# A change to a kernel

A Trainium2 kernel in raw Bass. Each change is traced through the code before it is run; then its result is given, and at the end why.

## The inputs

The reference program's inputs, by name, type and shape:

~~~text
x: float32 [6250, 512]
src: int32 [100000]
dst: int32 [100000]
node_vec1: float32 [6250, 1]
L0_gnn_W1: float32 [512, 8]
L0_gnn_b1: float32 [8]
L0_gnn_gamma: float32 [8]
L0_gnn_beta: float32 [8]
L0_gnn_W2: float32 [8, 512]
L0_gnn_b2: float32 [512]
L0_ffn_w_gate: float32 [1408, 512]
L0_ffn_w_up: float32 [1408, 512]
L0_ffn_w_down: float32 [512, 1408]
L1_gnn_alpha: float32 []
L1_gnn_W: float32 [512, 512]
L1_gnn_b: float32 [512]
L1_ffn_switch_w: float32 [16, 512]
L1_ffn_switch_b: float32 [16]
L1_ffn_expert_w: float32 [16, 512, 512]
L1_ffn_expert_b: float32 [16, 512]
~~~

## The kernel

This version passes the check below. Parts that the changes do not touch are left out, as marked.

~~~python
import concourse.bass as bass
from concourse import mybir
from contextlib import ExitStack
F32 = mybir.dt.float32
F32R = mybir.dt.float32r
BF16 = mybir.dt.bfloat16
F16 = mybir.dt.float16
I32 = mybir.dt.int32
I16 = mybir.dt.int16
U32 = mybir.dt.uint32
ALU = mybir.AluOpType
ACT = mybir.ActivationFunctionType
AX = mybir.AxisListType.X
ds = bass.ds
P = 128
N = 6250
D = 512
DK = D // P
NT = -(-N // P)
# ... lines 20 to 22 left out
EB = 7
EP = 112
C = EB * EP
U = 20
COLS = 4
V = 8
VS = 4
CU = -(-C // U)
CV = C // V
CX = C + U - 1
BY_U = -(-(1 << 16) // U)
assert all(n * BY_U >> 16 == n // U for n in range(C + 2 * U))
Q = 7
CQ = C // Q
BY_Q = -(-(1 << 16) // Q)
assert CQ * Q == C and all(n * BY_Q >> 16 == n // Q for n in range(C))
BY_T = -(-(1 << 17) // NT)
# ... lines 40 to 47 stand in the diff
LC = 6
OUTSIDE = -2.0 ** 122
HT = -(-NT // 2)
assert 4 * M * P <= E and 4 * M % V == 0 and M % MB == 0 and 4 * MB == U
assert (HT - 1) * -OUTSIDE < 2.0 ** 127
MC = 10
assert 4 * MC % V == 0 and MC <= M
CN = CQ + NT + 1
DX = max(CX, CN * Q)
RING = 4
# ... lines 58 to 62 left out
H = 8
H3 = 3 * H
HX = 32
F = 1408
FB = F // P
NX = 16
CAP = int(1.2 * N / NX)
ET = -(-CAP // P)
XW = D + 4
FIRST = 64
# ... lines 73 to 76 left out
class Steps:
    def __init__(self, eng, sem):
        self.eng, self.sem, self.n, self.i, self.per = eng, sem, 0, None, 0
    def body(self, i, per, first=0):
        self.i, self.per, self.start, self.k = i - first, per, self.n, 0
# ... lines 82 to 84 left out
    def step(self, ins):
        ins.then_inc(self.sem, 1)
        if self.i is None:
            self.n += 1
            self.eng.wait_ge(self.sem, self.n)
        else:
            self.k += 1
            self.eng.wait_ge(self.sem, self.i * self.per + (self.start + self.k))
def bc(ap, shape):
    return ap.to_broadcast(list(shape))
def wait_alone(eng, sem, value, fence):
    eng.wait_ge(sem, value)
    eng.sem_inc(fence, 1)
def gather_units(nc, pool, table, srcT, msg, landed, msg_ready, first=0):
    def arrived(u):
        pool.wait_ge(landed[u % 2], ((u - first) // 2 + 1) * V * 16)
        pool.sem_inc(msg_ready, V // VS)
# ... lines 102 to 108 left out
UNITS = 1024
def tally(eng, name):
    register = eng.alloc_register(name)
    eng.reg_mov(register, 0)
    return register
def built(nc, eng, register):
    return nc.s_assert_within(eng.snap(register), 0, NT * (CU + 1), skip_runtime_bounds_check_because="counts the units of the tiles")
def tile_range(eng, ranges, t):
    both = eng.value_load(ranges[0:1, ds(t, 1)], min_val=UNITS, max_val=(CU + 1) * UNITS + C - 1)
    return both % UNITS, both // UNITS
def chunk_at(nc, first, b, k, size):
    at = nc.s_assert_within(first + b * U + k, 0, CX - size, skip_runtime_bounds_check_because=
                            "first + units * U <= CX, as block A computes the ranges")
    return ds(at, size)
def build_unit(nc, dve, c0, units, units_done, dstT, first, numbers, rel, onehot, msg, rest, mstage, split, related, ready, used, msg_ready):
    with dve.Fori(0, units) as b:
        n = built(nc, dve, units_done)
        dve.wait_ge(msg_ready, (c0 + (U + VS - 1)) // VS + b * (U // VS))
        dve.wait_ge(used, n + 1)
        at = chunk_at(nc, c0, b, 0, U)
        hi, mid, lo = (mstage[:, :, j * H:(j + 1) * H] for j in range(3))
        nc.vector.tensor_copy(hi, msg[:, at, :]).then_inc(split, 1)
        dve.wait_ge(split, n * 3 + 1)
        nc.vector.tensor_tensor(rest[:], msg[:, at, :], hi, ALU.subtract).then_inc(split, 1)
        dve.wait_ge(split, n * 3 + 2)
        nc.vector.tensor_copy(mid, rest[:]).then_inc(split, 1)
        dve.wait_ge(split, n * 3 + 3)
        nc.vector.tensor_tensor(lo, rest[:], mid, ALU.subtract)
        nc.vector.tensor_scalar(rel, dstT[:, at], first, None, ALU.subtract).then_inc(related, 1)
        dve.wait_ge(related, n + 1)
        full = (P, U // 2, P, 2)
        nc.vector.tensor_tensor(onehot, bc(numbers.unsqueeze(1), full), bc(rel.rearrange("p (g j) -> p g j", j=2).unsqueeze(2), full),
# ... lines 141 to 178 stand in the diff
    for j in range(COLS):
        nc.tensor.matmul(acc[j * HX:(j + 1) * HX, :], own if j == 0 else zerob[:], identb[:], start=True, stop=False)
    with pe.Fori(0, units):
        n = built(nc, pe, units_done)
        pe.reg_mov(units_done, n + 1)
        pe.wait_ge(ready, n + 1)
        for k in range(U):
            j = k % COLS
            last = nc.tensor.matmul(acc[j * HX:j * HX + H3, :], mstage[:, k, :], onehot[:, k // 2, :, k % 2], start=False, stop=False)
        last.then_inc(used, 1)
    for j in range(COLS):
        last = nc.tensor.matmul(acc[j * HX:(j + 1) * HX, :], zerob[:], identb[:], start=False, stop=True)
    return last
GROUPS = ((0, 1, 2, 3), (4, 5, 6))
def groups(loop, part):
# ... lines 194 to 201 left out
    ahead = {(0, 1): [(part.sums, 0)], (1, 2): [(part.build, 1)], (4, 2): [(part.sums, 3)]} | {
# ... lines 203 to 264 left out
        self.gate, self.up, self.low, self.down = gate, up, low, down
        self.prepare = prepare
        self.build, self.sums, self.layer1 = build, sums, layer1
# ... lines 268 to 270 left out
def program(nc, x, src, dst, node_vec, W1, b1, gamma, beta, W2, b2, w_gate, w_up, w_down,
            alpha, Wg, bg, switch_w, switch_b, expert_w, expert_b, out):
    with ExitStack() as whole:
        def sb(ctx, name, shape, dt):
            return ctx.enter_context(nc.sbuf_tensor(name, shape, dt))
# ... lines 276 to 287 left out
        whole.enter_context(nc.allow_non_contiguous_dma(reason="small vectors and tables"))
        extremes = dram("extremes", (2, C), F32)
        lo_rows = dram("lo_rows", (C, P), BF16)
        hi_rows = dram("hi_rows", (C, P), BF16)
        lasts = dram("lasts", (1, NT), F32)
# ... lines 293 to 299 left out
        identb = sb(whole, "identb", [P, P], BF16)
        iota = sb(whole, "iota", [P, P], F32)
        srcT = sb(whole, "srcT", [P, C], I32)
        dstT = sb(whole, "dstT", [P, DX], I16)
# ... lines 304 to 307 left out
        units = sb(whole, "units", [1, CN], I32)
        counts = sb(whole, "counts", [1, NT], I32)
        zerob = sb(whole, "zerob", [P, HX], BF16)
# ... lines 311 to 313 left out
        firsts = sb(convs, "firsts", [P, NT], F32)
# ... lines 315 to 319 left out
        x_in = [[sem(f"a_x_in{j}_{k}") for k in range(G)] for j in range(2)]
        with ExitStack() as ctx:
# ... lines 322 to 371 left out
            def _(sp):
                full = (EP - 1) * EB * P
# ... lines 374 to 378 left out
                for lst, em, done in lists:
                    sp.dma_start(em[EA:EP - 1, :], lst[EA * EB * P:full].rearrange("(p c) -> p c", p=EP - 1 - EA)).then_inc(s[done], 16)
                    sp.dma_start(em[EP - 1:EP, 0:E - full], lst[full:E].rearrange("(p c) -> p c", p=1)).then_inc(s[done], 16)
# ... lines 382 to 393 left out
                sp.dma_start(extremes.rearrange("m (p b) -> p m b", p=EP), mm[:]).then_inc(s["ext_out"], 16)
                sp.wait_ge(s["ranges"], 1)
                sp.dma_start(lasts, row[0:1, 0, :]).then_inc(s["ext_out"], 16)
# ... lines 397 to 405 left out
            def _(pool):
# ... lines 407 to 421 left out
                nc.gpsimd.memset(dstT[:, C:DX], FAR).then_inc(s["const"], 1)
                nc.gpsimd.iota(number[:], [[1, P], [0, 2]], base=0, channel_multiplier=0,
                               allow_small_or_imprecise_dtypes=True).then_inc(s["numbers"], 1)
            @block.vector
            def _(dve):
# ... lines 427 to 451 left out
                def histogram(i, m):
# ... lines 453 to 456 left out
                    nc.vector.tensor_tensor(ol[:, n % HB], bc(number[:].unsqueeze(1), (P, HP, P, 2)), bc(lo_pairs, (P, HP, P, 2)),
                                            ALU.is_equal).then_inc(s["ol"], 1)
                    nc.vector.tensor_tensor(oh[:, n % HB], bc(number[:, 0:NT].unsqueeze(1), (P, HP, NT, 2)), bc(hi_pairs, (P, HP, NT, 2)),
                                            ALU.is_equal).then_inc(s["oh"], 1)
# ... lines 461 to 465 left out
                def spans():
                    full = (EP, EB, NT)
                    tiles = bc(iota[0:EP, 0:NT].unsqueeze(1), full)
# ... lines 469 to 475 left out
                def span_rows():
                    dve.wait_ge(s["span_ps"], 1)
                    nc.vector.tensor_reduce(spanr[:], pL[0][0:2 * NT, 0:EP], AX, ALU.max).then_inc(s["spanr"], 1)
# ... lines 479 to 494 left out
                def source_rows():
# ... lines 496 to 498 left out
                    nc.vector.scalar_tensor_tensor(src_f[:], row_i[:], float(NT), hi_i[:], ALU.mult, ALU.add).then_inc(s["lists_f"], 1)
# ... lines 500 to 521 left out
                dve.wait_ge(s["numbers"], 1)
# ... lines 523 to 556 left out
            def _(act):
# ... lines 558 to 565 left out
                for i in range(G):
# ... lines 567 to 569 left out
                    for k in range(G):
# ... lines 571 to 574 left out
                        nc.scalar.copy(xT[:, T % 2, :], pT[T % 2][:]).then_inc(s["xT"], 1)
# ... lines 576 to 582 left out
                    nc.scalar.copy(h1[:, i * G:(i + 1) * G, :].rearrange("p a b -> p (a b)"), hidden_at(i)).then_inc(s["h_used"], 1)
# ... lines 584 to 586 left out
            def _(pe):
# ... lines 588 to 644 left out
                nc.tensor.matmul(pD[:, 0:NT], identb[:], zeros[:], start=False, stop=True).then_inc(s["hist"], 1)
        ffn = whole.enter_context(ExitStack())
        wgu_hi = sb(ffn, "wgu_hi", [P, 2 * FB, DK, P], F32R)
        wgu_lo = sb(ffn, "wgu_lo", [P, 2 * FB, DK // 2, P], F32R)
        wscale = sb(ffn, "wscale", [P, 2 * FB, DK // 2], F32)
        onehot = sb(ffn, "onehot", [P, U, P], BF16)
        mstage = sb(ffn, "mstage", [P, U, H3], BF16)
# ... lines 652 to 658 stand in the diff
        hi_in = [sem(f"b_hi_in{j}") for j in range(LB)]
        landed = [sem(f"b_landed{h}") for h in range(2)]
        with ExitStack() as ctx:
            msg = sb(ctx, "msg_b", [P, CX, H3], BF16)
            sc = sb(ctx, "sc", [P, 3, FB], F32)
            vec = sb(ctx, "vec", [P, 3, H], F32)
            agg = sb(ctx, "agg", [P, NT, H], F32)
# ... lines 666 to 671 left out
            picked = sb(ctx, "picked", [P, 2, U, H], F32)
            prest = sb(ctx, "prest", [P, U, H], F32)
# ... lines 674 to 676 left out
            far = sb(ctx, "far", [P, 4 * P], BF16)
            lo8 = sb(ctx, "lo8", [P, LB, 4 * P], BF16)
            hi8 = sb(ctx, "hi8", [HT, LB, 4 * P], BF16)
            los = sb(ctx, "los", [P, AHEAD, 2, 4 * P], BF16)
            beside = sb(ctx, "beside", [P, AHEAD, 4 * P], BF16)
            outside = sb(ctx, "outside", [P, H, HT], BF16)
# ... lines 683 to 688 stand in the diff
            wdraw = sb(weights, "wdraw", [P, FB, P], F32)
            wdq = sb(weights, "wdq", [P, FB, P], F32)
            under_q = sb(weights, "under_q", [P, FB, P], F32)
            wdT = sb(weights, "wdT", [P, 2, FB, P], F32R)
# ... lines 693 to 701 stand in the diff
            pairs = [o[:].rearrange("p u n -> p (u n)").rearrange("p (g n j) -> p g n j", n=P, j=2) for o in onehots]
            block = ctx.enter_context(nc.Block())
            def piece_at(g, back):
                g -= back
                if g < 0:
                    return None, 0
                if g < MW * 2 * FB:
                    return ("wide", g // MW) if g % MW == 0 else (None, 0)
                i, r = divmod(g - (MW * 2 * FB + 1), MD)
                return ("down", i) if r == 0 and 0 <= i < DK else (None, 0)
            assert MW * 2 * FB + 1 + MD * (DK - 1) + 5 < M
            @block.sync
            def _(sp):
                def low(g):
                    if g >= LB:
                        sp.wait_ge(s["evens"], g - LB + 1)
                        sp.wait_ge(s["odds"], g - LB + 1)
                        sp.wait_ge(s["besides"], g - LB + 1)
                    sp.dma_start(lo8[:, g % LB, :], lo_rows[g * 4:g * 4 + 4, :].rearrange("c q -> (c q)").partition_broadcast(P)).then_inc(lo_in[g % LB], 16)
                    sp.dma_start(hi8[:, g % LB, :], hi_rows[g * 4:g * 4 + 4, :].rearrange("c q -> (c q)").partition_broadcast(HT)).then_inc(hi_in[g % LB], 16)
# ... lines 722 to 726 left out
                def down(i):
                    if i > 0:
                        sp.wait_ge(s["d_wq"], i)
                    sp.dma_start(wdraw[:].rearrange("p a b -> p (a b)"), w_down[i * P:(i + 1) * P, :]).then_inc(wd_in, 16)
                def keep(i):
                    sp.wait_ge(s["d_lo"], (i + 1) * 3)
                    for j in range(2):
                        sp.dma_start(wd_rows[:, :, j, i * P:(i + 1) * P].rearrange("b f o -> f b o"),
                                     wdT[:, j, :, :].bitcast(F32)).then_inc(s["d_out"], 16)
                for g in range(LB):
                    low(g)
                wide(0)
                wide(1)
# ... lines 740 to 745 stand in the diff
                    for back in (0, 5):
                        kind, i = piece_at(g, back)
                        if back == 0 and kind == "wide" and i + 2 < 2 * FB:
                            wide(i + 2)
                        if back == 0 and kind == "down" and i + 1 < DK:
                            down(i + 1)
                        if back == 5 and kind == "down":
# ... lines 753 to 760 stand in the diff
            @block.gpsimd
            def _(pool):
                nc.gpsimd.memset(lanes[:, 2:3], 1.0).then_inc(s["lanes"], 1)
                nc.gpsimd.iota(lanes[:, 0:2], [[-P, 2]], base=0, channel_multiplier=-1, allow_small_or_imprecise_dtypes=True).then_inc(s["lanes"], 1)
                nc.gpsimd.memset(beside[:], 0.0).then_inc(s["lanes"], 1)
                nc.gpsimd.iota(lanes[:, 3:4], [[0, 1]], base=P, channel_multiplier=1, allow_small_or_imprecise_dtypes=True).then_inc(s["lanes"], 1)
                nc.gpsimd.memset(outside[:], 0.0).then_inc(s["blanked"], 1)
                pool.wait_ge(s["blanked"], 1)
                nc.gpsimd.affine_select(out=outside[:], in_=outside[:], compare_op=ALU.not_equal, fill=OUTSIDE, base=0,
                                        pattern=[[0, H], [1, HT]], channel_multiplier=-1).then_inc(s["numbers"], 1)
                nc.gpsimd.iota(numbers, [[1, P], [0, 2]], base=0, channel_multiplier=0, allow_small_or_imprecise_dtypes=True).then_inc(s["numbers"], 1)
                nc.gpsimd.iota(number[:], [[1, CN]], base=0, channel_multiplier=0, allow_small_or_imprecise_dtypes=True).then_inc(s["numbered"], 1)
                nc.gpsimd.memset(msg[:, C:CX, :], 0.0).then_inc(s["tail"], 1)
                pool.wait_ge(s["tail"], 1)
                gather_units(nc, pool, hid1_rows, srcT, msg, landed, s["msg"], 4 * M // V)
                pool.sem_inc(s["msg"], U // VS)
            @block.vector
            def _(dve):
                own = Steps(dve, s["dve"])
                def quantize(w, q, n):
                    full = (P, n, P)
# ... lines 782 to 787 left out
                def wide(q):
                    j, at = q % 2, q // 2 + q % 2 * FB
# ... lines 790 to 799 left out
                def wide_rest(q):
                    j, at = q % 2, q // 2 + q % 2 * FB
                    dve.wait_ge(s["hi"], q + 1)
                    nc.vector.tensor_tensor(wgu_lo[:, at], pW[:, j].rearrange("p (e b) c -> p e b c", b=2)[:, :, 1, :],
                                            wgu_hi[:, at].rearrange("p (e b) c -> p e b c", b=2)[:, :, 1, :].bitcast(F32),
                                            ALU.subtract).then_inc(s["lo_done"], 1)
                def down(i):
                    dve.wait_ge(wd_in, (i + 1) * 16)
                    quantize(wdraw[:], [wdq[:], under_q[:]], FB)
                    nc.vector.tensor_tensor(wdq[:], wdq[:], bc(sc[:, 0, 0:FB].unsqueeze(2), (P, FB, P)), ALU.mult).then_inc(s["d_wq"], 1)
                    dve.wait_ge(s["d_wq"], i + 1)
                def down_rest(i, m):
                    g = slice(4 * m, min(4 * m + 4, FB))
                    dve.wait_ge(s["d_hi"], i * 3 + m + 1)
                    nc.vector.tensor_tensor(wdT[:, 1, g, :], pW[:, m % 2, 0:g.stop - g.start, :],
                                            wdT[:, 0, g, :].bitcast(F32), ALU.subtract).then_inc(s["d_lo"], 1)
                def odd(g):
                    dve.wait_ge(lo_in[g % LB], (g // LB + 1) * 16)
                    if g >= AHEAD:
                        dve.wait_ge(s["prod"], g - AHEAD + 1)
                    nc.vector.tensor_scalar(los[:, g % AHEAD, 1, :], lo8[:, g % LB, :], lanes[:, 3:4], None, ALU.is_equal).then_inc(s["odds"], 1)
                def pick(g):
                    dve.wait_ge(s["prod"], g + 1)
                    if g >= 2 * MB and g % MB == 0:
                        dve.wait_ge(s["picked"], (g // MB - 1) * 4 - 2)
                    nc.vector.tensor_reduce(picked[:, g // MB % 2, 4 * (g % MB):4 * (g % MB) + 4, :].rearrange("p (b c) f -> p b (c f)", b=2),
                                            pG[g % AHEAD][:, :, 0:2 * H * HT].rearrange("p b (c h) -> p b c h", h=HT),
                                            AX, ALU.max).then_inc(s["reduced"], 1)
                def split_picked(q, m):
                    value = picked[:, q % 2]
                    part = [msg[:, q * U:(q + 1) * U, j * H:(j + 1) * H] for j in range(3)]
                    if m == 0:
                        dve.wait_ge(s["reduced"], (q + 1) * MB)
                    if q > 0 or m > 0:
                        dve.wait_ge(s["picked"], q * 4 + m)
# ... lines 835 to 842 left out
                    last.then_inc(s["picked"], 1)
# ... lines 844 to 847 left out
                dve.sem_inc(s["parts"], 1)
# ... lines 849 to 851 left out
                for g in range(M):
                    pick(g)
                    if g + AHEAD < M:
# ... lines 855 to 866 left out
                        if kind == "wide" and back == 0:
                            wide(i)
                        if kind == "down" and back == 0:
                            down(i)
                for m in range(4):
# ... lines 872 to 877 stand in the diff
                lists = ext[0:1].rearrange("a m (u q) -> a m u q", q=Q)
                own.step(nc.vector.tensor_reduce(u[0][:, 0:CQ], lists[:, 0], AX, ALU.min))
                own.step(nc.vector.tensor_reduce(u[1][:, 0:CQ], lists[:, 1], AX, ALU.max))
                own.step(nc.vector.tensor_scalar_min(ur[0:1, 0:2, 0:CQ], ur[0:1, 0:2, 0:CQ], float(NT - 1)))
                own.step(nc.vector.tensor_sub(u[1][:, 0:CQ], u[1][:, 0:CQ], u[0][:, 0:CQ]))
                own.step(nc.vector.scalar_tensor_tensor(u[2][:, 0:CQ], u[0][:, 0:CQ], float(FIRST), u[1][:, 0:CQ], ALU.mult, ALU.add))
# ... lines 884 to 886 left out
                own.step(nc.vector.tensor_copy(units[:], u[0]))
                own.step(nc.vector.tensor_single_scalar(units[:], units[:], 16, ALU.arith_shift_right))
                own.step(nc.vector.tensor_copy(u[0], units[:]))
                own.step(nc.vector.scalar_tensor_tensor(u[1], u[0], -float(RING), number[:], ALU.mult, ALU.add))
                own.step(nc.vector.scalar_tensor_tensor(u[2], u[1], float(FIRST * FIRST), u[2], ALU.mult, ALU.add))
                own.step(nc.vector.tensor_copy(units[:], u[2]))
                v = [tr[0:1, j, :] for j in range(6)]
                tile = iota[0:1, 0:NT]
                own.step(nc.vector.tensor_scalar(v[1], v[0], -1.0, 0.0, ALU.add, ALU.max))
# ... lines 896 to 900 left out
                own.step(nc.vector.tensor_sub(v[2], v[1], tile))
                a, b = scan(nc, own, v, 2, 3, NT, ALU.max)
                own.step(nc.vector.tensor_add(v[4], v[a], tile))
                own.step(nc.vector.tensor_scalar_add(v[5], v[4], 1.0))
# ... lines 905 to 926 stand in the diff
                b1_, gamma_, beta_ = (bc(vec[:, j, :].unsqueeze(1), full) for j in range(3))
                def tt(o, a, b, op):
                    own.step(nc.vector.tensor_tensor(o, a, b, op))
                per_node = lambda v: bc(v[:].unsqueeze(2), full)
                tt(agg[:], agg[:], hid[:], ALU.add)
                tt(agg[:], agg[:], per_node(dinv), ALU.mult)
                tt(agg[:], agg[:], b1_, ALU.add)
                own.step(nc.vector.tensor_reduce(mean[:], agg[:], AX, ALU.add))
                own.step(nc.vector.tensor_scalar_mul(mean[:], mean[:], 1.0 / H))
                tt(agg[:], agg[:], per_node(mean), ALU.subtract)
                tt(sq, agg[:], agg[:], ALU.mult)
                own.step(nc.vector.tensor_reduce(var[:], sq, AX, ALU.add))
                own.step(nc.vector.tensor_scalar(var[:], var[:], 1.0 / H, EPS, ALU.mult, ALU.add))
# ... lines 940 to 942 left out
                tt(agg[:], agg[:], per_node(rstd), ALU.mult)
                tt(agg[:], agg[:], gamma_, ALU.mult)
                tt(agg[:], agg[:], beta_, ALU.add)
                own.step(nc.vector.tensor_scalar_max(agg[:], agg[:], 0.0))
                tt(hid[:], agg[:], per_node(dinv), ALU.mult)
# ... lines 948 to 954 left out
            def _(act):
                def wide(q):
                    act.wait_ge(s["ps"], q + 1)
                    nc.scalar.copy(wgu_hi[:, q // 2 + q % 2 * FB].rearrange("p a c -> p (a c)"),
                                   pW[:, q % 2].rearrange("p a c -> p (a c)")).then_inc(s["hi"], 1)
                def down(i, m):
                    if i > 0 and m == 0:
                        act.wait_ge(s["d_out"], i * 32)
                    g = slice(4 * m, min(4 * m + 4, FB))
                    act.wait_ge(s["d_ps"], i * 3 + m + 1)
                    nc.scalar.copy(wdT[:, 0, g, :], pW[:, m % 2, 0:g.stop - g.start, :]).then_inc(s["d_hi"], 1)
                def low(g):
                    act.wait_ge(lo_in[g % LB], (g // LB + 1) * 16)
                    if g > 0:
                        act.wait_ge(s["evens"], g)
                    nc.scalar.activation(far[:], lo8[:, g % LB, :], ACT.Abs, bias=lanes[:, 0:1]).then_inc(s["far"], 1)
                    if g >= AHEAD:
                        act.wait_ge(s["prod"], g - AHEAD + 1)
                    act.wait_ge(hi_in[g % LB], (g // LB + 1) * 16)
                    nc.scalar.activation(beside[0:HT, g % AHEAD, :], hi8[:, g % LB, :], ACT.Abs, bias=lanes[0:HT, 0:1]).then_inc(s["besides"], 1)
                    act.wait_ge(s["far"], g + 1)
                    nc.scalar.activation(los[:, g % AHEAD, 0, :], far[:], ACT.Relu, bias=lanes[:, 2:3], scale=-1.0).then_inc(s["evens"], 1)
                act.wait_ge(s["lanes"], 4)
# ... lines 978 to 983 stand in the diff
                            down(i, 2)
                        if kind == "down" and back == 1:
                            down(i, 0)
# ... lines 987 to 994 stand in the diff
            def _(pe):
                def products(g):
                    pe.wait_ge(s["besides"], g + 1)
                    pe.wait_ge(s["evens"], g + 1)
                    pe.wait_ge(s["odds"], g + 1)
                    if g >= AHEAD:
                        pe.wait_ge(s["reduced"], g - AHEAD + 1)
                    for k in range(4):
                        into = pG[g % AHEAD][:, k // 2, k % 2 * H * HT:(k % 2 + 1) * H * HT]
                        nc.tensor.matmul(into, beside[:, g % AHEAD, k * P:(k + 1) * P], outside[:].rearrange("p f h -> p (f h)"), start=True, stop=False)
                        for b in range(2):
                            for j in range(3):
                                last = nc.tensor.matmul(into, los[:, g % AHEAD, b, k * P:(k + 1) * P], parts[:, j, b].rearrange("p f h -> p (f h)"),
                                                        start=False, stop=(b == 1 and j == 2))
                    last.then_inc(s["prod"], 1)
                def wide(q):
# ... lines 1011 to 1013 left out
                    for k in range(DK):
                        last = nc.tensor.transpose(pW[:, q % 2, k, :], wq[:, q % 2, k, :], ident[:])
                    last.then_inc(s["ps"], 1)
                def down(i, m):
                    if m == 0:
                        pe.wait_ge(s["d_wq"], i + 1)
                        pe.wait_ge(s["lo_done"], 2 * FB)
                    if i > 0 or m == 2:
                        pe.wait_ge(s["d_lo"], i * 3 + (1 if m == 2 else 0))
                    for k in range(4 * m, min(4 * m + 4, FB)):
                        last = nc.tensor.transpose(pW[:, m % 2, k - 4 * m, :], wdq[:, k, :], ident[:])
                    last.then_inc(s["d_ps"], 1)
                pe.wait_ge(s["numbers"], 1)
                pe.wait_ge(s["parts"], 1)
                for g in range(AHEAD):
                    products(g)
                for g in range(M):
# ... lines 1031 to 1036 left out
                            down(i, 1)
                        if kind == "wide" and back == 1:
                            wide(i)
                    if g + AHEAD < M:
                        products(g + AHEAD)
# ... lines 1042 to 1056 stand in the diff
            "related x1 var std rs xn xT_ps xT_hi xT_lo gate_ps up_ps gate_a gate_b up_a up_b silu hmul h_hi h_lo down x2 var2 std2 rs2 "
            "xn2 row_hi row_lo dve".split())}
        landed = [sem(f"c_landed{h}") for h in range(2)]
        lo_in = [sem(f"c_lo_in{j}") for j in range(LC)]
        hi_in = [sem(f"c_hi_in{j}") for j in range(LC)]
# ... lines 1062 to 1065 left out
        with ExitStack() as ctx:
            msg = sb(ctx, "msg_c", [P, CX, H], F32)
            mrest = sb(ctx, "mrest", [P, U, H], F32)
# ... lines 1069 to 1073 left out
            far = sb(ctx, "far_c", [P, 4 * P], BF16)
# ... lines 1075 to 1079 left out
            parts = sb(ctx, "parts_c", [P, 3, 2, H, HT], BF16)
# ... lines 1081 to 1090 left out
            def part(name, *shape):
# ... lines 1092 to 1094 left out
                at = small[:, taken[0]:taken[0] + n]
# ... lines 1096 to 1110 left out
            fetched = [accs[0], accs[1], gates]
# ... lines 1112 to 1123 left out
            numbers = sb(ctx, "numbers_c", [P, P, 2], BF16)[:]
            rel = sb(ctx, "rel_c", [P, U], BF16)[:]
            pairs = onehot[:].rearrange("p u n -> p (u n)").rearrange("p (g n j) -> p g n j", n=P, j=2)
# ... lines 1127 to 1130 left out
            def before_tile(eng, name, i, k, n):
                if not isinstance(i, int) or i * G + k >= n:
                    eng.wait_ge(s[name], i * G + (k - n + 1))
# ... lines 1134 to 1136 left out
            def _(pool):
                nc.gpsimd.memset(msg[:, C:CX, :], 0.0).then_inc(s["tail"], 1)
                pool.wait_ge(s["tail"], 1)
# ... lines 1140 to 1143 left out
                nc.gpsimd.memset(outside[:], 0.0).then_inc(s["blanked"], 1)
                pool.wait_ge(s["blanked"], 1)
# ... lines 1146 to 1148 left out
                pool.sem_inc(s["msg"], U // VS)
            @block.sync
            def _(sp):
                def load_x(i, k):
                    last = isinstance(i, int) and i * G + k == NT - 1
                    rows = LAST if last else P
                    sp.dma_start(xr[0:rows, k, :], x[ds((i * G + k) * P, rows), :]).then_inc(x_in[k], 16)
                def low(g):
                    if g >= LC:
                        sp.wait_ge(s["evens"], g - LC + 1)
                        sp.wait_ge(s["odds"], g - LC + 1)
                        sp.wait_ge(s["besides"], g - LC + 1)
                    sp.dma_start(lo8[:, g % LC, :], lo_rows[g * 4:g * 4 + 4, :].rearrange("c q -> (c q)").partition_broadcast(P)).then_inc(lo_in[g % LC], 16)
                    sp.dma_start(hi8[:, g % LC, :], hi_rows[g * 4:g * 4 + 4, :].rearrange("c q -> (c q)").partition_broadcast(HT)).then_inc(hi_in[g % LC], 16)
                for g in range(LC):
                    low(g)
                full = (NT - 1) * P
                sp.wait_ge(s["nv_clear"], 1)
                for j in range(COLS):
                    for m in range(3):
                        at = j * HX + m * H
                        sp.dma_start(w2b[at:at + H, :], W2).then_inc(s["small_in"], 16)
                for m in range(3):
                    sp.dma_start(w2b[H3 + m:H3 + m + 1, :], b2.rearrange("(a n) -> a n", a=1)).then_inc(s["small_in"], 16)
                for g in range(LC, MC):
                    low(g)
                sp.dma_start(nv[:, 0:NT - 1], node_vec[0:full, :].rearrange("(t p) a -> p (t a)", p=P)).then_inc(s["small_in"], 16)
                sp.dma_start(nv[0:LAST, NT - 1:NT], node_vec[full:N, :]).then_inc(s["small_in"], 16)
# ... lines 1177 to 1182 left out
                def rows(i, k, j):
                    T = i * G + k
                    wait_alone(sp, s["x2"], T + 2, s["fence_sp"])
                    sp.dma_start(x2_rows[ds(T * P, P), :], xr[:, k, :]).then_inc(x2_out[k], 16)
# ... lines 1187 to 1198 left out
            def _(pe):
# ... lines 1200 to 1202 left out
                def products(g):
                    pe.wait_ge(s["besides"], g + 1)
                    pe.wait_ge(s["evens"], g + 1)
                    pe.wait_ge(s["odds"], g + 1)
                    if g >= AHEAD:
                        pe.wait_ge(s["reduced"], g - AHEAD + 1)
# ... lines 1209 to 1215 left out
                    last.then_inc(s["prod"], 1)
                pe.wait_ge(s["outsides"], 1)
                pe.wait_ge(s["parts"], 1)
# ... lines 1219 to 1221 left out
                units_done = tally(pe, "units_done2")
                def sums(i, k, j):
# ... lines 1224 to 1232 left out
                    sum_columns(nc, pe, T, units_done, ranges, own_rows[:, j, :], mstage, identb, zerob, sums_at(i, k), pairs,
                                s["onehot"], s["used"]).then_inc(s["agg"], 1)
# ... lines 1235 to 1291 left out
            def _(act):
                def low(g):
                    act.wait_ge(lo_in[g % LC], (g // LC + 1) * 16)
                    if g > 0:
                        act.wait_ge(s["evens"], g)
                    nc.scalar.activation(far[:], lo8[:, g % LC, :], ACT.Abs, bias=lanes[:, 0:1]).then_inc(s["far"], 1)
                    if g >= AHEAD:
                        act.wait_ge(s["prod"], g - AHEAD + 1)
                    act.wait_ge(hi_in[g % LC], (g // LC + 1) * 16)
                    nc.scalar.activation(beside[0:HT, g % AHEAD, :], hi8[:, g % LC, :], ACT.Abs, bias=lanes[0:HT, 0:1]).then_inc(s["besides"], 1)
                    act.wait_ge(s["far"], g + 1)
                    nc.scalar.activation(los[:, g % AHEAD, 0, :], far[:], ACT.Relu, bias=lanes[:, 2:3], scale=-1.0).then_inc(s["evens"], 1)
# ... lines 1304 to 1309 left out
                def sums(i, k, j):
                    T = i * G + k
                    act.wait_ge(s["agg"], T + 1)
                    before_tile(act, "conv", i, k - j, 1)
                    nc.scalar.copy(aggT[:, j, :], sums_at(i, k)).then_inc(s["aggT"], 1)
                def layer1(i, k, j):
# ... lines 1316 to 1321 left out
                    nc.scalar.activation(xn[:, j % 2, :], layer_at(i, k), ACT.Relu, scale=dinv[:, ds(T, 1)]).then_inc(s["relu"], 1)
# ... lines 1323 to 1333 left out
                def turn(i, k, j):
                    T, g = i * G + k, int(k >= 4)
                    act.wait_ge(s["xT_ps"], T + 1)
                    nc.scalar.copy(xT[g][:, 0, :, j * P:(j + 1) * P], turn_at(i, k)).then_inc(s["xT_hi"], 1)
# ... lines 1338 to 1342 left out
                def up(i, g, f):
# ... lines 1344 to 1352 left out
                    nc.scalar.copy(hT[:, slot, 0, 0:n], sil[:, 0:n]).then_inc(s["h_hi"], 1)
# ... lines 1354 to 1357 left out
                def rows(i, k, j):
# ... lines 1359 to 1366 left out
                    nc.scalar.copy(pair[:, k % 2, 0, :], xn[:, j % 2, :]).then_inc(s["row_hi"], 1)
# ... lines 1368 to 1370 left out
            def _(dve):
# ... lines 1372 to 1376 left out
                dve.sem_inc(s["parts"], 1)
                def odd(g):
                    dve.wait_ge(lo_in[g % LC], (g // LC + 1) * 16)
                    if g >= AHEAD:
                        dve.wait_ge(s["prod"], g - AHEAD + 1)
                    nc.vector.tensor_scalar(los[:, g % AHEAD, 1, :], lo8[:, g % LC, :], lanes[:, 3:4], None, ALU.is_equal).then_inc(s["odds"], 1)
                def pick(g):
                    dve.wait_ge(s["prod"], g + 1)
                    nc.vector.tensor_reduce(msg[:, 4 * g:4 * g + 4, :].rearrange("p (b c) f -> p b (c f)", b=2),
                                            fetched[g % AHEAD][:, :, 0:2 * H * HT].rearrange("p b (c h) -> p b c h", h=HT),
                                            AX, ALU.max).then_inc(s["reduced"], 1)
# ... lines 1388 to 1398 left out
                dve.wait_ge(s["reduced"], MC)
                dve.sem_inc(s["msg"], 4 * MC // VS)
                units_done = tally(dve, "units_done2")
# ... lines 1402 to 1404 left out
                def build(i, k, j):
                    T = i * G + k
                    before_tile(dve, "agg", i, k, 3)
                    nc.vector.tensor_copy(own_rows[:, j, :], own3[:, ds(T, 1), :].rearrange("p a b -> p (a b)")).then_inc(s["own_rows"], 1)
                    build_unit(nc, dve, *at_tile.pop(0), units_done, dstT, first_id[:], numbers, rel, pairs, msg, mrest, mstage, s["split"], s["related"], s["onehot"], s["used"], s["msg"])
                    own.step(nc.vector.tensor_scalar_add(first_id[:], first_id[:], float(P)))
# ... lines 1411 to 1461 left out
                def low(i, g, f):
                    step, n, slot = steps_before(i, g, f), len(GROUPS[g]) * P, (g * FB + f) % 2
                    dve.wait_ge(s["hmul"], step + 2)
                    dve.wait_ge(s["h_hi"], step + 1)
                    nc.vector.tensor_tensor(hT[:, slot, 1, 0:n], sil[:, 0:n], hT[:, slot, 0, 0:n].bitcast(F32),
                                            ALU.subtract).then_inc(s["h_lo"], 1)
# ... lines 1468 to 1504 left out
        with ExitStack() as ctx:
            sums_memory = ExitStack()
            agg = sb(sums_memory, "agg3", [P, NT, D], F32)
# ... lines 1508 to 1564 left out
            pW = pb(sums_banks, "pW3", [P, D], F32)
# ... lines 1566 to 1656 left out
            def _(pool):
# ... lines 1658 to 1680 left out
                def gather(e, m):
                    n, at = sizes[m], e * ET + m
# ... lines 1683 to 1703 left out
            def _(sp):
# ... lines 1705 to 1764 left out
            def _(pe):
# ... lines 1766 to 1787 left out
                def loaded(register, top_):
# ... lines 1789 to 1791 left out
                def sums(i, k):
                    T = i * G + k
                    with pe.Fori(0, loaded(ahead_tile, CN)):
                        u = count(pe, at_unit, CN - 2)
                        pair = loaded(ahead_unit, FIRST * FIRST * RING)
                        tiles = pair % FIRST
                        wait_alone(pe, s["rows_ready"], u + 1, s["fence_pe"])
                        at = nc.s_assert_within(pair // (FIRST * FIRST), 0, RING - 1, skip_runtime_bounds_check_because="block B's table of units")
# ... lines 1800 to 1833 left out
                def turn(i, k):
# ... lines 1835 to 1838 left out
                    into, _ = turned_rows(i, k)
# ... lines 1840 to 1923 left out
            def _(act):
# ... lines 1925 to 2040 left out
            def _(dve):
# ... lines 2042 to 2070 left out
                def add_pending(v):
                    wait_alone(dve, s["mm_done"], v + 4, s["fence_dve"])
                    at = agg_at(count(dve, pending, NT - 1))
                    nc.vector.tensor_tensor(at, at, pV[:, ds((v + 1) % 2, 1), :].rearrange("p a b -> p (a b)"),
                                            ALU.add).then_inc(s["added"], 1)
                def sums(i, k):
                    with dve.Fori(0, tile_units(dve, i * G + k)):
                        u = count(dve, at_unit, CN - 1)
                        pair = unit(dve, u)
                        first, tiles = pair // FIRST % FIRST, pair % FIRST
# ... lines 2081 to 2120 left out
                full = (P, G, NX)
# ... lines 2122 to 2134 left out
                    dve.sem_inc(s["onehot"], 1)
# ... lines 2136 to 2248 left out
def split3(nc, own, out3, val, rest):
    parts = [out3[:, 0:NT, j * H:(j + 1) * H] for j in range(3)]
# ... lines 2251 to 2275 left out
~~~

## The check

Each version is built for the chip and then run in the instruction-level simulator with its race detector on. The run must end, and the outputs must be finite and agree with the reference within bounds. A version can fail by a data race, a semaphore race, a deadlock, NaN or inf, wrong values, a read of memory that it has not written, or a refusal by the build. The simulator fills memory that was never written with NaN and refuses most reads of bytes that still belong to an earlier tile.

## Change 1, to the kernel above

~~~diff
--- before.py
+++ after.py
@@ -40,8 +40,8 @@
 assert all(n * BY_T >> 17 == n // NT for n in range(NT * P)) and (NT * P - 1) * BY_T < 1 << 24
 M = 110
 MB = 5
-MW = 4
-MD = 5
+MW = 3
+MD = 10
 AHEAD = 3
 LR = 4
 LB = 6
@@ -141,38 +141,51 @@
                                 ALU.is_equal).then_inc(ready, 1)
         dve.reg_mov(units_done, n + 1)
         dve.wait_ge(ready, n + 1)
-def build(nc, dve, b, n, c0, t, firsts, dstT, numbers, rel, pairs, msg, mstage, related, ready, msg_ready):
-    dve.wait_ge(msg_ready, (c0 + (U + VS - 1)) // VS + b * (U // VS))
-    at = chunk_at(nc, c0, b, 0, U)
-    nc.vector.tensor_scalar(rel, dstT[:, at], firsts[:, ds(t, 1)], None, ALU.subtract).then_inc(related, 1)
-    nc.vector.tensor_copy(mstage[:], msg[:, at, :])
-    dve.wait_ge(related, n + 1)
-    full = (P, U // 2, P, 2)
-    nc.vector.tensor_tensor(pairs, bc(numbers.unsqueeze(1), full), bc(rel.rearrange("p (g j) -> p g j", j=2).unsqueeze(2), full),
-                            ALU.is_equal).then_inc(ready, 1)
 def load_range(eng, ahead, ranges, t):
-    eng.reg_mov(ahead, eng.value_load(ranges[0:1, ds(t, 1)], min_val=UNITS, max_val=(CU + 1) * UNITS + C - 1))
-def build_units_beside(nc, dve, t, ahead, units_done, free, ended, ranges, firsts, dstT, numbers, rel, pairs, msg, mstage, related, ready, used, msg_ready):
-    both = nc.s_assert_within(dve.snap(ahead), UNITS, (CU + 1) * UNITS + C - 1, skip_runtime_bounds_check_because="checked when it was loaded")
-    with dve.Fori(0, both // UNITS) as b:
+    eng.reg_mov(ahead, eng.value_load(ranges[0:1, t:t + 1], min_val=UNITS, max_val=(CU + 1) * UNITS + C - 1))
+def range_loaded(nc, eng, ahead):
+    both = nc.s_assert_within(eng.snap(ahead), UNITS, (CU + 1) * UNITS + C - 1, skip_runtime_bounds_check_because="checked when it was loaded")
+    return both % UNITS, both // UNITS
+def room_for(nc, eng, room):
+    return nc.s_assert_within(eng.snap(room), 1, NT * (CU + 1) + 1, skip_runtime_bounds_check_because="units of the tiles, plus one")
+def build_units_beside(nc, dve, t, ahead, units_done, room, ranges, firsts, dstT, numbers, rel, pairs, related, ready, used):
+    c0, units = range_loaded(nc, dve, ahead)
+    dve.reg_mov(room, 1)
+    with dve.Fori(0, units) as b:
         n = built(nc, dve, units_done)
-        dve.wait_ge(used, nc.s_assert_within(dve.snap(free), 1, NT * (CU + 1) + 1, skip_runtime_bounds_check_because="units of the tiles, plus one"))
-        build(nc, dve, b, n, both % UNITS, t, firsts, dstT, numbers, rel, pairs, msg, mstage, related, ready, msg_ready)
+        dve.wait_ge(used, room_for(nc, dve, room))
+        at = chunk_at(nc, c0, b, 0, U)
+        nc.vector.tensor_scalar(rel, dstT[:, at], firsts[:, t:t + 1], None, ALU.subtract).then_inc(related, 1)
+        dve.wait_ge(related, n + 1)
+        full = (P, U // 2, P, 2)
+        nc.vector.tensor_tensor(pairs, bc(numbers.unsqueeze(1), full), bc(rel.rearrange("p (g j) -> p g j", j=2).unsqueeze(2), full),
+                                ALU.is_equal).then_inc(ready, 1)
         dve.reg_mov(units_done, n + 1)
-        dve.reg_mov(free, n + 2)
-    dve.reg_mov(free, built(nc, dve, ended) + 1)
-    dve.reg_mov(ended, built(nc, dve, units_done))
+        dve.reg_mov(room, n + 2)
     load_range(dve, ahead, ranges, t + 1)
-def sum_rows(nc, pe, t, units_done, ranges, mstage, identb, zerob, acc, pairs, ready, used):
-    _, units = tile_range(pe, ranges, t)
+def stage_units_beside(nc, act, t, ahead, units_done, room, ranges, msg, mstage, staged, used, msg_ready):
+    c0, units = range_loaded(nc, act, ahead)
+    act.reg_mov(room, 1)
+    with act.Fori(0, units) as b:
+        n = built(nc, act, units_done)
+        act.wait_ge(used, room_for(nc, act, room))
+        act.wait_ge(msg_ready, (c0 + (U + VS - 1)) // VS + b * (U // VS))
+        nc.scalar.copy(mstage[:], msg[:, chunk_at(nc, c0, b, 0, U), :]).then_inc(staged, 1)
+        act.reg_mov(units_done, n + 1)
+        act.reg_mov(room, n + 2)
+    load_range(act, ahead, ranges, t + 1)
+def sum_rows(nc, pe, t, ahead, units_done, ranges, mstage, identb, zerob, acc, pairs, ready, staged, used):
+    _, units = range_loaded(nc, pe, ahead)
     nc.tensor.matmul(acc, identb[:], zerob[:, 0:H3], start=True, stop=False)
     with pe.Fori(0, units):
         n = built(nc, pe, units_done)
         pe.reg_mov(units_done, n + 1)
         pe.wait_ge(ready, n + 1)
+        pe.wait_ge(staged, n + 1)
         for k in range(U):
             last = nc.tensor.matmul(acc, pairs[:, k // 2, :, k % 2], mstage[:, k, :], start=False, stop=False)
         last.then_inc(used, 1)
+    load_range(pe, ahead, ranges, t + 1)
     return nc.tensor.matmul(acc, identb[:], zerob[:, 0:H3], start=False, stop=True)
 def sum_columns(nc, pe, t, units_done, ranges, own, mstage, identb, zerob, acc, onehot, ready, used):
     _, units = tile_range(pe, ranges, t)
@@ -652,7 +665,7 @@
         next_stage()
         s = {n: sem("b_" + n) for n in (
             "numbered lanes ext_in fence small_in wq ps hi lo_done dve msg onehot used agg agg_used var std hid2 stored "
-            "tail picked d_wq d_ps d_hi d_lo d_out evens odds blanked besides prod reduced parts far numbers related".split())}
+            "tail picked d_wq d_ps d_hi d_lo d_out evens odds blanked besides prod reduced parts far numbers related staged fetched".split())}
         w_in = [sem(f"b_w_in{j}") for j in range(2)]
         wd_in = sem("b_wd_in")
         lo_in = [sem(f"b_lo_in{j}") for j in range(LB)]
@@ -683,6 +696,8 @@
             parts = sb(ctx, "parts", [P, 3, 2, H, HT], BF16)
             numbers = sb(ctx, "numbers_b", [P, P, 2], BF16)[:]
             rels = sb(ctx, "rels", [P, 2, U], BF16)
+            ext = sb(ctx, "ext", [1, 2, C], F32)
+            tr = sb(ctx, "tr", [1, 6, NT], F32)
             weights = ExitStack()
             wraw = sb(weights, "wraw", [P, 2, DK, P], F32)
             wq = sb(weights, "wq", [P, 2, DK, P], F32)
@@ -693,9 +708,7 @@
             weights.close()
             onehots = [onehot, sb(ctx, "onehot_b", [P, U, P], BF16)]
             mstages = [mstage, sb(ctx, "mstage_b", [P, U, H3], BF16)]
-            ext = sb(ctx, "ext", [1, 2, C], F32)
             ur = sb(ctx, "ur", [1, 3, CN], F32)
-            tr = sb(ctx, "tr", [1, 6, NT], F32)
             ti = sb(ctx, "ti", [1, 2, NT], I32)
             pW = pb(ctx, "pW", [P, 2, DK, P], F32)
             pG = [pb(ctx, f"pG{j}", [P, 2, 512], F32) for j in range(AHEAD)]
@@ -740,6 +753,8 @@
                 down(0)
                 for j, v in enumerate((b1, gamma, beta)):
                     sp.dma_start(vec[:, j, :], v.partition_broadcast(P)).then_inc(s["small_in"], 16)
+                sp.dma_start(ext[0:1, :, :], extremes.rearrange("(a m) c -> a m c", a=1)).then_inc(s["ext_in"], 16)
+                sp.dma_start(tr[0:1, 0, :], lasts).then_inc(s["ext_in"], 16)
                 for g in range(M):
                     if g + LB < M:
                         low(g + LB)
@@ -753,8 +768,6 @@
                             keep(i)
                 sp.wait_ge(s["d_out"], DK * 32)
                 sp.wait_ge(s["lo_done"], 2 * FB)
-                sp.dma_start(ext[0:1, :, :], extremes.rearrange("(a m) c -> a m c", a=1)).then_inc(s["ext_in"], 16)
-                sp.dma_start(tr[0:1, 0, :], lasts).then_inc(s["ext_in"], 16)
                 sp.wait_ge(s["hid2"], 1)
                 sp.dma_start(hid2_rows.rearrange("(p t) f -> p t f", t=NT), hid[:]).then_inc(s["stored"], 16)
                 sp.wait_ge(s["stored"], 16)
@@ -872,6 +885,7 @@
                     split_picked(M // MB - 1, m)
                 dve.wait_ge(s["picked"], M // MB * 4)
                 dve.sem_inc(s["msg"], 4 * M // VS)
+                dve.sem_inc(s["fetched"], 1)
                 dve.wait_ge(s["ext_in"], 32)
                 u = [ur[0:1, j, :] for j in range(3)]
                 own.step(nc.vector.memset(ur[:], 1.0))
@@ -905,22 +919,19 @@
                 own.step(nc.vector.tensor_sub(v[5][:, 1:NT], v[4][:, 1:NT], v[4][:, 0:NT - 1]))
                 own.step(nc.vector.tensor_copy(counts[:], v[5]))
                 dve.wait_ge(s["numbers"], 2)
-                units_done, free, ended, ahead = (tally(dve, n) for n in ("units_done", "free", "ended", "ahead"))
-                dve.reg_mov(free, 1)
+                units_done, room, ahead = (tally(dve, n) for n in ("units_done", "room", "ahead"))
                 load_range(dve, ahead, ranges, 0)
-                def reduce(t, j):
+                def reduce(t):
                     dve.wait_ge(s["agg"], t + 1)
-                    nc.vector.tensor_reduce(agg[:, ds(t, 1), :].rearrange("p a b -> p (a b)"),
-                                            pW[:, j, 0, 0:H3].rearrange("p (a f) -> p f a", f=H), AX, ALU.add).then_inc(s["agg_used"], 1)
-                def tile(t, j):
-                    build_units_beside(nc, dve, t, ahead, units_done, free, ended, ranges, firsts, dstT, numbers, rels[:, j, :], pairs[j], msg, mstages[j],
-                                       s["related"], s["onehot"], s["used"], s["msg"])
-                tile(0, 0)
-                with dve.Fori(0, NT // 2) as h:
-                    for j in range(2):
-                        tile(h * 2 + (j + 1), 1 - j)
-                        reduce(h * 2 + j, j)
-                reduce(NT - 1, 0)
+                    nc.vector.tensor_reduce(agg[:, t, :], pW[:, t % 2, 0, 0:H3].rearrange("p (a f) -> p f a", f=H), AX, ALU.add).then_inc(s["agg_used"], 1)
+                def tile(t):
+                    build_units_beside(nc, dve, t, ahead, units_done, room, ranges, firsts, dstT, numbers, rels[:, t % 2, :], pairs[t % 2],
+                                       s["related"], s["onehot"], s["used"])
+                tile(0)
+                for t in range(NT):
+                    if t + 1 < NT:
+                        tile(t + 1)
+                    reduce(t)
                 dve.wait_ge(s["agg_used"], NT + 2)
                 dve.wait_ge(s["small_in"], 48)
                 full = (P, NT, H)
@@ -978,6 +989,8 @@
                 for g in range(AHEAD):
                     low(g)
                 for g in range(M):
+                    if g + AHEAD < M:
+                        low(g + AHEAD)
                     for back in (4, 1):
                         kind, i = piece_at(g, back)
                         if kind == "down" and back == 4:
@@ -987,8 +1000,13 @@
                             down(i, 1)
                         if kind == "wide" and back == 1:
                             wide(i)
-                    if g + AHEAD < M:
-                        low(g + AHEAD)
+                units_done, room, ahead = (tally(act, n) for n in ("units_done", "room", "ahead"))
+                act.wait_ge(s["fetched"], 1)
+                load_range(act, ahead, ranges, 0)
+                for t in range(NT):
+                    if t >= 2:
+                        act.wait_ge(s["agg"], t - 1)
+                    stage_units_beside(nc, act, t, ahead, units_done, room, ranges, msg, mstages[t % 2], s["staged"], s["used"], s["msg"])
                 act.wait_ge(s["var"], 1)
                 nc.scalar.activation(rstd[:], var[:], ACT.Sqrt).then_inc(s["std"], 1)
             @block.tensor
@@ -1042,15 +1060,13 @@
                 pe.wait_ge(s["d_lo"], DK * 3)
                 pe.sem_inc(s["used"], 1)
                 pe.sem_inc(s["agg_used"], 2)
-                units_done = tally(pe, "units_done")
-                def tile(t, j):
+                units_done, ahead = (tally(pe, n) for n in ("units_done", "ahead"))
+                load_range(pe, ahead, ranges, 0)
+                for t in range(NT):
+                    j = t % 2
                     pe.wait_ge(s["agg_used"], t + 1)
-                    sum_rows(nc, pe, t, units_done, ranges, mstages[j], identb, zerob, pW[:, j, 0, 0:H3], pairs[j],
-                             s["onehot"], s["used"]).then_inc(s["agg"], 1)
-                with pe.Fori(0, NT // 2) as h:
-                    for j in range(2):
-                        tile(h * 2 + j, j)
-                tile(NT - 1, 0)
+                    sum_rows(nc, pe, t, ahead, units_done, ranges, mstages[j], identb, zerob, pW[:, j, 0, 0:H3], pairs[j],
+                             s["onehot"], s["staged"], s["used"]).then_inc(s["agg"], 1)
         next_stage()
         s = {n: sem("c_" + n) for n in (
             "tail lanes evens odds besides blanked outsides prod reduced parts far small_in nv_clear msg fence fence_sp fence_pe fence_dve onehot used split agg own_rows aggT conv relu "
~~~

### Trace

1. Hunks in order.
 - Constants: `MW` 4→3, `MD` 5→10.
 - Helpers: `build` is removed. `build_units_beside` loses the copy into `mstage`. `stage_units_beside` puts it on ACT. `sum_rows` takes its range from a register and waits on `staged`.
 - Semaphores `staged` and `fetched` are added.
 - `ext` and `tr` move out of the bytes shared with `weights`.
 - SP: the two `ext_in` DMAs move ahead of the `g` loop, before the waits on `d_out` and `lo_done`.
 - DVE: `fetched` is incremented; the tiles are unrolled with constant `t`.
 - ACT: `low(g + AHEAD)` goes before the pieces; the staging loop is added.
 - PE: the tiles are unrolled with register `ahead`.

2. Do the new constants fit the loop? FB is 11, so the wide pieces start at 0, 3, ..., 63. The down pieces start at 67, 77, 87 and 97. The assert gives 3*22 + 1 + 30 + 5 = 102 < 110. The largest printed `back` is 5, reached at 102, so every piece is finished in the loop. SP loads `wide(i + 2)` at 3i, and DVE uses it at 3i+6.

3. Can the new ACT order lock up? At ACT trip g, `low(g+3)` waits for `prod` >= g+1, which `products(g)` gives at PE trip g-3. That product needs `odds` g+1 from DVE trip g-3 and ACT's `low(g)` from ACT trip g-3. Its data come from SP trip g-6. All are earlier trips.
 At g = 68, `low(71)` needs PE trip 65, and then ACT `down(0,0)` and `down(0,1)` wait for `d_ps` of PE trip 68. PE's `down(0, ...)` waits for `lo_done` 22. The last wide piece starts at 63, and its rest depends on ACT `wide(21)` at 64. For i = 1, ACT at 78 waits for `d_out` 32, from SP trip 72. Nothing points forward. The `back` of `wide_rest` and some PE piece lines are left out; the printed waits close no cycle.

4. The early DMA into `ext` and `tr`. The old place was held behind `d_out` and `lo_done` because the bytes lay under the weights. Both are now allocated before `weights = ExitStack()` and kept in `ctx`, so no weight shares their bytes. DVE still runs `dve.wait_ge(s["ext_in"], 32)`, the full count of two DMAs. `extremes` and `lasts` are written in block A under `ext_out`; the wait for it is in left-out lines, and nothing printed in block B ever supplied it.

5. What else did the old `ext_in` wait protect? It also delayed `memset(ur[:], 1.0)` until `d_out` finished. Offsets from the weights' base: `wraw` 0–4096, `wq` 4096–8192, `wdraw` 8192–13824, `wdq` to 19456, `under_q` to 25088, `wdT` to 36352. Over them now lie `onehot_b` 0–5120, `mstage_b` 5120–6080, `ur` (CN = 112+49+1 = 162, so 1944 bytes) to about 8024, and `ti` to about 8416. None reaches `wdT`, which `keep` reads.
 `ur` lies over `wq`, last read by PE's transposes. DVE's `wide_rest` waited for `hi` 22, which ACT gave after `ps` 22. `ti` touches `wdraw`, whose DMA DVE waited on with `wd_in` and whose reader DVE itself waited out with `d_wq`. The lost wait uncovers nothing.

6. `mstages[1]` is now written by ACT at bytes 5120–6080, in the first half of `wq`. Its last reader is PE's `wide(20)`, and ACT waited for `ps` 21. The DVE writes came before that. `fetched` also follows all of DVE's pieces. `mstage` itself has no earlier user printed in this block.

7. Space. `ext` is 6272 bytes and `tr` 1176, so the peak with the weights grows by 7448. Printed block B buffers come to about 68180. Adding 36352 for the weights, 7448, 73840 for `ffn` and about 7300 of the whole-kernel tensors gives about 193 KB. The usable space is about 208 KiB, 212992 bytes. The hidden ones are small by what their uses show, but the total cannot be formed. It leaves a modest risk.

8. ACT's reads of `msg`. Could Pool's increments meet the wait in place of DVE's? ACT first waits for `fetched` 1. DVE increments it after `wait_ge(s["picked"], M // MB * 4)` and after `sem_inc(s["msg"], 110)`. So 110 is already in the count, and only Pool's ordered increments remain. The final count is 110 + 43*2 + 5 = 201; the largest wait is (803+3)//4 = 201. That closes both data and semaphore.

9. Buffer reuse within a tile. PE starts `used` at 1. Unit n waits for `room`: 1 on the first trip, then n+2 before unit n+1. PE's unit n makes `used` n+2. So both ACT and DVE wait for the previous unit's matmuls. PE waits for `ready` n+1 and `staged` n+1, so it cannot read a half-made pair. Each of these three semaphores (`used`, `ready`, `staged`) has one incrementing engine.

10. Reuse across tiles, where `room` falls back to 1. ACT tile 2 waits for `agg` 1, which the last matmul of tile 0 gives; tile 48 waits for 47, tile 46. DVE runs `tile(2)` after `reduce(0)`, which waited for `agg` 1, and `tile(48)` after `reduce(46)`, `agg` 47. Matmuls complete in program order, as the Trainium skill states in "TensorE: Matmul & The Clock Gate". That covers `pairs`, `rels` and `mstages` alike.

11. Deadlock between the three? PE tile t waits for `agg_used` t+1, starting at 2. Tile 1 needs 2, tile 2 needs `reduce(0)`. DVE, in `tile(t+1)` before `reduce(t)`, needs PE to consume units of t+1, which needs only `reduce(t-1)`, already issued. ACT tile t+1 needs `agg` t, tile t-1. At the end DVE waits for `agg_used` 51 = 2 + 49. It goes through.

12. PSUM. `pW[:, j]` is 4*128*4 = 2048 bytes, a bank each. DVE reads bank t%2 while PE may write the other; PE returns to it only after `reduce`. ACT touches no PSUM here, and its last `pW` copies are before DVE's `d_lo` work, on which PE waits with `d_lo` 12.

13. Operands and registers. `nc.scalar.copy` is BF16 SBUF to BF16 SBUF, [128, 20, 24] both sides, and exact. `agg[:, t, :]` is [128, 8], matching the reduction of [128, 8, 3]. `firsts[:, t:t+1]` is a [P, 1] fp32 scalar. Range column 49 is loaded at the end, as DVE's `load_range(t + 1)` with t = 48 already did; its writer is left out. `range_loaded` snaps `ahead` before the loop, and the reload is after it, so `c0` stays. `rel` is read after `related` n+1. Unrolled loops add registers and instructions; their allocation is not shown.

14. Weighing. No printed line gives a race, a cycle, a wrong value or unwritten bytes. The riskiest new access is ACT's copy from `msg` into `mstages[1]`, over old `wq` bytes; `act.wait_ge(s["fetched"], 1)` with the `agg` wait closes it. Left over are the SBUF total, the unrolled registers and the hidden piece lines. The forecast is a pass.

Verdict before the run: it passes the check (chance of passing: 80 in 100).

### Result

The version passed the check. It also gave the right result on a Trainium2 chip.

## Why change 1 passed

A near version failed with a data race:

~~~text
RaceCondition: Single-core race (core 0)
WRITE(ext) without proper synchronization with prior op WRITE(wdraw) that updates b_wd_in to 16, but this WRITE only waited on b_wd_in >= 0 since its last clear or decrement (64 increments before that are not counted). Both are SDMA packets (numbered per (queue, engine) ring, over the whole run, in the order their producers registered them): prior is packets on HWDGE queue of SP (qSPDynamicHW) engines 0,1,2,3,4,5,6,7,8,9,10,11,12,13,14,15 (#75 on engine 0); current is packets on HWDGE queue of SP (qSPDynamicHW) engines 0 (#79 on engine 0): same ring (engine 0), but no packet from #75 up to (no [cut]
[cut]
~~~

From that version to this one:

~~~diff
--- before.py
+++ after.py
@@ -697,4 +697,6 @@
             numbers = sb(ctx, "numbers_b", [P, P, 2], BF16)[:]
             rels = sb(ctx, "rels", [P, 2, U], BF16)
+            ext = sb(ctx, "ext", [1, 2, C], F32)
+            tr = sb(ctx, "tr", [1, 6, NT], F32)
             weights = ExitStack()
             wraw = sb(weights, "wraw", [P, 2, DK, P], F32)
@@ -707,7 +709,5 @@
             onehots = [onehot, sb(ctx, "onehot_b", [P, U, P], BF16)]
             mstages = [mstage, sb(ctx, "mstage_b", [P, U, H3], BF16)]
-            ext = sb(ctx, "ext", [1, 2, C], F32)
             ur = sb(ctx, "ur", [1, 3, CN], F32)
-            tr = sb(ctx, "tr", [1, 6, NT], F32)
             ti = sb(ctx, "ti", [1, 2, NT], I32)
             pW = pb(ctx, "pW", [P, 2, DK, P], F32)
~~~

The easiest place to break is the early DMA of `extremes` into `ext`. SP now issues it after `down(0)` and the three small loads into `vec`, before the `g` loop, while the weight buffers are in use. The version before the change issued it after `sp.wait_ge(s["d_out"], DK * 32)` and `sp.wait_ge(s["lo_done"], 2 * FB)`, which protected bytes shared with the weights.

In the near version `ext` was allocated after `weights.close()`. Counted from the base of the weights it fills 6080 to 12352, and `wdraw` fills 8192 to 13824. `down(0)` had just started its own DMA into `wdraw`. The message names that pair: WRITE(ext) after WRITE(wdraw), with `b_wd_in` waited on only for 0. Sharing SP's queue does not order them. The Trainium skill's page "DMA: Bandwidth & Descriptors" makes the completion semaphore the ordering. `tr` would have lain at 14304 to 15480, over `wdq`; no message for it is printed.

Here `ext` and `tr` stand above `weights = ExitStack()`, so no weight shares their bytes and the early DMAs need no wait on the weights. DVE still takes `dve.wait_ge(s["ext_in"], 32)` before reading. On ACT, `act.wait_ge(s["fetched"], 1)` and the waits on `agg` guard the moved staging copy.

The trace in hindsight. The forecast was right. Step 4 decided it: both buffers "are now allocated before `weights = ExitStack()`". Step 5 properly asked what the removed delay had also covered, and its offsets recount: `wdraw` 8192 to 13824, `ur` to 8024, `ti` to about 8416. Steps 8 to 11 recount too: 110 + 86 + 5 = 201, and 2 + 49 = 51. Steps 3, 4, 7 and 13 leaned partly on left-out lines: some piece calls, the wait on `ext_out`, the full SBUF total, and the writer of range column 49. The result settles the build doubts about space and registers, and the run completed without a deadlock or a reported race.

To carry over. When a DMA is moved ahead of a wait, compute which bytes its destination shares with closed allocations and which accesses that wait held off; either the buffer leaves the shared region, or the wait stays, or other waits cover those accesses.
